# A change to a kernel

A Trainium2 kernel in raw Bass. Each change is traced through the code before it is run; then its result is given, and at the end why.

## The inputs

From the reference program:

~~~python
kernel_name = 'mk_decoder_preln_d4_seqx_r8_c445e1'
~~~

The reference program's inputs, by name, type and shape:

~~~text
x: float32 [32, 56, 128]
ctx_1024: float32 [32, 1500, 128]
mask_Bx1x1xS2_ff0: float32 [32, 1, 1, 1500]
L0_attn_key: float32 [2, 256, 128]
L0_attn_value: float32 [2, 256, 128]
L0_attn_in_proj_weight: float32 [384, 128]
L0_attn_out_proj_weight: float32 [128, 128]
L0_xattn_ln_m_w: float32 [128]
L0_xattn_ln_m_b: float32 [128]
L0_xattn_ln_l_w: float32 [128]
L0_xattn_ln_l_b: float32 [128]
L0_xattn_Wq: float32 [128, 512]
L0_xattn_Wkv: float32 [128, 1024]
L0_xattn_Wout: float32 [512, 128]
L0_ffn_Wr: float32 [8, 128]
L0_ffn_W1: float32 [8, 128, 512]
L0_ffn_b1: float32 [8, 512]
L0_ffn_Wo: float32 [512, 128]
L0_ffn_bo: float32 [128]
L0_ffn_gamma: float32 [128]
L0_ffn_beta: float32 [128]
L1_attn_time_maa_x: float32 [128]
L1_attn_time_maa_w: float32 [128]
L1_attn_time_maa_k: float32 [128]
L1_attn_time_maa_v: float32 [128]
L1_attn_time_maa_r: float32 [128]
L1_attn_time_maa_g: float32 [128]
L1_attn_time_maa_w1: float32 [128, 160]
L1_attn_time_maa_w2: float32 [5, 32, 128]
L1_attn_time_decay: float32 [128]
L1_attn_time_decay_w1: float32 [128, 64]
L1_attn_time_decay_w2: float32 [64, 128]
L1_attn_time_faaaa: float32 [2, 64]
L1_attn_Wr: float32 [128, 128]
L1_attn_Wk: float32 [128, 128]
L1_attn_Wv: float32 [128, 128]
L1_attn_Wg: float32 [128, 128]
L1_attn_Wo: float32 [128, 128]
L1_attn_ln_w: float32 [128]
L1_attn_ln_b: float32 [128]
L1_xattn_Wq: float32 [128, 128]
L1_xattn_bq: float32 [128]
L1_xattn_Wkv: float32 [128, 256]
L1_xattn_bkv: float32 [256]
L1_xattn_Wp: float32 [128, 128]
L1_xattn_bp: float32 [128]
L1_ffn_centroids: float32 [8, 128]
L1_ffn_ln_g: float32 [8, 128]
L1_ffn_ln_b: float32 [8, 128]
L1_ffn_w1: float32 [8, 128, 512]
L1_ffn_b1: float32 [8, 512]
L1_ffn_w2: float32 [8, 512, 128]
L1_ffn_b2: float32 [8, 128]
L2_attn_W_dt: float32 [128, 128]
L2_attn_b_dt: float32 [128]
L2_attn_W_B: float32 [16, 128]
L2_attn_W_C: float32 [16, 128]
L2_attn_A_log: float32 [128, 16]
L2_attn_D: float32 [128]
L2_xattn_w_cq: float32 [128]
L2_xattn_b_cq: float32 []
L2_xattn_w_c: float32 [128]
L2_xattn_b_c: float32 []
L2_xattn_w_q: float32 [128]
L2_xattn_b_q: float32 []
L2_xattn_W_l: float32 [128, 512]
L2_xattn_b_l: float32 [128]
L2_ffn_ln1_weight: float32 [128]
L2_ffn_ln1_bias: float32 [128]
L2_ffn_ln2_weight: float32 [128]
L2_ffn_ln2_bias: float32 [128]
L2_ffn_qkv_weight: float32 [192, 128]
L2_ffn_proj_weight: float32 [128, 128]
L2_ffn_router_weight: float32 [8, 128]
L2_ffn_moe_w1: float32 [8, 128, 256]
L2_ffn_moe_w2: float32 [8, 256, 128]
L3_attn_norm_scale: float32 [128]
L3_attn_wq: float32 [128, 16, 64]
L3_attn_wk: float32 [128, 16, 64]
L3_attn_wv: float32 [128, 16, 64]
L3_attn_w_out: float32 [16, 64, 128]
L3_attn_b_out: float32 [128]
L3_xattn_W: float32 [128, 256]
L3_xattn_b: float32 [128]
L3_ffn_w_gate: float32 [128, 16]
L3_ffn_w_noise: float32 [128, 16]
L3_ffn_W1: float32 [16, 128, 256]
L3_ffn_b1: float32 [16, 256]
L3_ffn_W2: float32 [16, 256, 128]
L3_ffn_b2: float32 [16, 128]
~~~

## The kernel

This version passes the check below. Parts that the changes do not touch are left out, as marked.

~~~python
from contextlib import ExitStack, contextmanager
import numpy as np
import concourse.bass as bass
from concourse import mybir
F32 = mybir.dt.float32
ALU = mybir.AluOpType
ACT = mybir.ActivationFunctionType
AX = mybir.AxisListType
BATCH, SEQ, D = 32, 56, 128
PAIRS = BATCH // 2
PT = 2 * SEQ
TOK = BATCH * SEQ
GROUP = 4
GT = GROUP * PT
CTX, TILES = 1500, 12
TP = CTX // TILES
BANKC = 4 * TP
# ... lines 18 to 24 left out
        def sb(label, shape):
            return es.enter_context(nc.sbuf_tensor(f"{name}_{label}", shape, F32))
# ... lines 27 to 31 left out
def bc(ap, shape):
    return ap.to_broadcast(shape)
# ... lines 34 to 38 left out
def normalise(nc, g, name, rounds, gain=None, shift=None):
    x, h_n, h_t, sq, ident, half = g["x"], g["h_n"], g["h_t"], g["sq"], g["ident"], g["half"]
    full = [PT, PAIRS, D]
    with stage(nc, name, "loaded summed mean centred squared sumsq var rstd normed turned copied") as (s, sb, ps):
        sums, mean, ssq, var, rstd = (sb(f"s{k}", [PT, PAIRS]) for k in range(5))
        aff = sb("affine", [D, 2])
        turn = ps("turn", [D, 4, 512])
        with nc.Block() as block:
# ... lines 47 to 53 left out
            def _(v):
                for k, (kind, eps) in enumerate(rounds):
# ... lines 56 to 64 left out
                        v.tensor_tensor(h_n[:], src[:], bc(mean[:, :, None], full), ALU.subtract).then_inc(s["centred"], 1)
# ... lines 66 to 69 left out
                    v.tensor_scalar(var[:], ssq[:], 1.0 / D, eps, ALU.mult, ALU.add).then_inc(s["var"], 1)
                    v.wait_ge(s["rstd"], n)
                    v.tensor_tensor(h_n[:], src[:], bc(rstd[:, :, None], full), ALU.mult).then_inc(s["normed"], 1)
            @block.gpsimd
            def _(pool):
                for k in range(len(rounds)):
                    pool.wait_ge(s["var"], k + 1)
                    pool.tensor_tensor(rstd[:], var[:], half[0:PT, 0:PAIRS], ALU.pow).then_inc(s["rstd"], 1)
            @block.scalar
            def _(act):
                centred = 0
                for k, (kind, eps) in enumerate(rounds):
                    if kind == "layer":
                        centred += 1
                        act.wait_ge(s["centred"], centred)
# ... lines 85 to 93 left out
                for b in range(4):
                    act.wait_ge(s["turned"], b + 1)
                    act.activation(h_t[:, b * GT:(b + 1) * GT], turn[:, b, 0:GT], ACT.Identity,
                                   scale=aff[:, 0:1] if gain is not None else 1.0,
                                   bias=aff[:, 1:2] if shift is not None else 0.0).then_inc(s["copied"], 1)
# ... lines 99 to 105 left out
HEADS = 16
# ... lines 107 to 118 left out
def softmax_vector(v, s, n, R, scores, mask, pr, mx, ls, rl):
# ... lines 120 to 124 left out
    v.tensor_reduce(mx, pr, AX.X, ALU.max).then_inc(s["rowmax"], 1)
    v.wait_ge(s["rowmax"], n)
    v.tensor_tensor(pr, pr, bc(mx[:, :, None], full), ALU.subtract).then_inc(s["shifted"], 1)
    v.wait_ge(s["probs"], n)
    v.tensor_reduce(ls, pr, AX.X, ALU.add).then_inc(s["rowsum"], 1)
    v.wait_ge(s["rowsum"], n)
    v.reciprocal(rl, ls).then_inc(s["inverse"], 1)
def turn_probs(pe, s, n, R, scores, pr, ident):
    pe.wait_ge(s["probs"], n)
    for h in range(HEADS):
        mm = pe.transpose(scores[0:R, h // 4, (h % 4) * R:(h % 4 + 1) * R], pr[:, h, :], ident[0:R, 0:R])
    mm.then_inc(s["turned"], 1)
def narrow_attention(nc, g, name, R, count, src, mask, scale, wqkv, wo_add, order=None):
    ident, h_t, x = g["ident"], g["h_t"], g["x"]
    last = "o_copied" if order else "done"
    names = ("loaded projected evacuated staged_q staged_k staged_h v_ready v_copied scores masked rowmax shifted "
             "probs rowsum inverse turned pt_act pt_vec pv o_ready o_turned o_copied out_ready done out2 added")
    with stage(nc, name, names) as (s, sb, ps):
# ... lines 143 to 145 left out
        pr = sb("pr", [R, HEADS, R]); pt = sb("pt", [R, HEADS, R]); on = sb("on", [R, D]); ot = sb("ot", [D, R])
        mx = sb("mx", [R, HEADS]); ls = sb("ls", [R, HEADS]); rl = sb("rl", [R, HEADS])
        o_t = sb("o_t", [D, TOK]) if order else None
        scores = ps("scores", [D, 4, 512]); pv = ps("pv", [D, 512]); mi = ps("mi", [D, 3, 512])
        with nc.Block() as block:
# ... lines 151 to 155 left out
            def _(pe):
# ... lines 157 to 164 left out
                with pe.Fori(0, count) as i:
# ... lines 166 to 176 left out
                    mm.then_inc(s["pv"], 1)
                    wait(pe, s, n, "o_ready")
                    pe.transpose(mi[:, 1, 0:R], on[:], ident[0:R, 0:R]).then_inc(s["o_turned"], 1)
# ... lines 180 to 182 left out
                if order:
                    pe.wait_ge(s["o_copied"], count)
                    for t in range(PAIRS):
# ... lines 186 to 189 left out
            def _(act):
                for b in range(8):
                    act.wait_ge(s["projected"], b + 1)
                    dst = (q_t if b < 4 else k_t)[:, (b % 4) * GT:(b % 4 + 1) * GT]
                    act.activation(dst, scores[:, b % 4, 0:GT], ACT.Copy, scale=scale if b < 4 else 1.0)\
# ... lines 195 to 197 left out
                with act.Fori(0, count) as i:
                    n = i + 1
                    act.wait_ge(s[last], i)
                    act.activation(src.fixed(hs), src.part(h_t, i), ACT.Copy).then_inc(s["staged_h"], 1)
                    act.activation(src.fixed(qs), src.part(q_t, i), ACT.Copy).then_inc(s["staged_q"], 1)
                    wait(act, s, n, "v_ready")
                    act.activation(vs[:], mi[0:R, 0, 0:D], ACT.Copy).then_inc(s["v_copied"], 1)
                    wait(act, s, n, "shifted")
                    act.activation(pr[:], pr[:], ACT.Exp).then_inc(s["probs"], 1)
                    wait(act, s, n, "turned")
                    act.activation(pt[:, 0:8, :].rearrange("k (a b) q -> k a (b q)", a=2), scores[0:R, 0:2, 0:4 * R], ACT.Copy)\
                        .then_inc(s["pt_act"], 1)
                    wait(act, s, n, "o_turned")
                    if order:
                        act.activation(order(o_t, i), mi[:, 1, 0:R].rearrange("d (b t) -> d b t", t=BATCH), ACT.Copy)\
                            .then_inc(s["o_copied"], 1)
                    else:
                        act.activation(ot[:], mi[:, 1, 0:R], ACT.Copy).then_inc(s["o_copied"], 1)
            @block.vector
            def _(v):
                v.wait_ge(s["evacuated"], 8)
                v.wait_ge(s["loaded"], 64)
                with v.Fori(0, count) as i:
                    n = i + 1
                    v.wait_ge(s[last], i)
                    v.tensor_tensor(src.heads(kb), src.all_heads(k_t, i), src.mask(hm), ALU.mult).then_inc(s["staged_k"], 1)
                    softmax_vector(v, s, n, R, scores, mk, pr[:], mx[:], ls[:], rl[:])
                    wait(v, s, n, "turned")
                    v.tensor_copy(pt[:, 8:16, :].rearrange("k (a b) q -> k a (b q)", a=2), scores[0:R, 2:4, 0:4 * R])\
                        .then_inc(s["pt_vec"], 1)
                    wait(v, s, n, "pv", "inverse")
                    v.tensor_tensor(on.rearrange("q (h e) -> q h e", h=HEADS), pv[0:R, 0:D].rearrange("q (h e) -> q h e", h=HEADS),
                                    bc(rl[:, :, None], [R, HEADS, 8]), ALU.mult).then_inc(s["o_ready"], 1)
# ... lines 231 to 237 left out
def l0_attention(nc, g, a):
    normalise(nc, g, "n0", [("layer", 1e-5)])
    narrow_attention(nc, g, "a0", PT, PAIRS, PairTokens, g["consts"]["causal_mask"], 8 ** -0.5,
                     a["L0_attn_in_proj_weight"], a["L0_attn_out_proj_weight"])
def rounds(eng, body):
    body(0)
    with eng.Fori(1, PAIRS - 1) as i:
        body(i)
    body(PAIRS - 1)
def l0_cross(nc, g, a):
    normalise(nc, g, "n1", [("layer", 1e-5), ("layer", 1e-5)], a["L0_xattn_ln_l_w"], a["L0_xattn_ln_l_b"])
    ident, ones, x, h_t, half = g["ident"], g["ones"], g["x"], g["h_t"], g["half"]
    QH, C, S = 8, 4, SEQ
    names = ("loaded negb heads heads_copied q_made q_act q_vec ctx0 ctx1 stats mv var rstd centred z_ready "
             "lat_ready q_ready turned freed0 freed1 scores max_ctx max_lat negmax probs sums inverse diag pl pv ol_copied mixed "
             "o_norm o_ready out_ready done")
    with stage(nc, "x0", names) as (s, sb, ps):
# ... lines 255 to 286 stand in the diff
                for dst, drm in ((wqt[:], a["L0_xattn_wq_t"]), (wkt[:], a["L0_xattn_wk_t"]), (wv[:], a["L0_xattn_wv"]), (wout[:], a["L0_xattn_wout"]),
                                 (ab[:, 0:1], a["L0_xattn_ln_m_w"]), (ab[:, 1:2], a["L0_xattn_ln_m_b"])):
                    sp.dma_start(dst, drm).then_inc(s["loaded"], 16)
                def body(i):
                    for j in range(2):
                        if not (isinstance(i, int) and i == 0):
                            sp.wait_ge(s["centred"], cnt(i, j, 1, -1))
                        sp.dma_start(cx[j][:], a["ctx"][bass.ds(i * 2 + j, 1), :, :, :].rearrange("o p t d -> (o p) t d")).then_inc(s[f"ctx{j}"], 16)
                rounds(sp, body)
            @block.tensor
            def _(pe):
                pe.wait_ge(s["loaded"], 96)
                for h in range(QH):
                    mm = pe.matmul(sc[:, h // 4, (h % 4) * D:(h % 4 + 1) * D], wqt[:, h, :], wkt[:, h, :], start=True, stop=True)
                mm.then_inc(s["heads"], 1)
                pe.wait_ge(s["heads_copied"], 1)
                for k in range(4 * QH):
                    if k >= 2:
                        pe.wait_ge(s["q_act" if k % 2 == 0 else "q_vec"], k // 2)
                    pe.matmul(sc[:, k % 2, 0:GT], mh[:, k // 4, :], h_t[:, (k % 4) * GT:(k % 4 + 1) * GT], start=True, stop=True)\
                        .then_inc(s["q_made"], 1)
# ... lines 308 to 332 stand in the diff
                    return mm
                def front(i, j, b):
                    def turn_context(bank):
                        for t in range(4):
                            mm = pe.transpose(bank[:, t * TP:(t + 1) * TP], z[j][:, 4 * b + t, :], ident[0:TP, 0:TP])
                        return mm
                    def latents(bank):
                        pe.transpose(bank[0:S, C * S:C * S + D], lt[j][:], ident[:])
                        for c in range(C):
                            mm = pe.matmul(bank[0:PT, c * S:(c + 1) * S], ql[j][:, 2 * c:2 * c + 2, :], lt[j][:], start=True, stop=True)
                        if j == 1 and not (isinstance(i, int) and i == 0):
                            mm = pair_out(i - 1, bank)
                        return mm
                    if b == 0:
                        pe.wait_ge(s["z_ready"], cnt(i, j, 1, 1))
                    if b < 3:
                        group(*front_group(i, j, b), turn_context)
                    else:
# ... lines 351 to 357 stand in the diff
                    elif not (isinstance(i, int) and i == 0 and j == 0):
                        if c == 0:
# ... lines 360 to 365 stand in the diff
                        if turned is not None and b < 2:
                            turned(b)
                    mm.then_inc(s["scores"], 1)
                def body(i):
                    for j in range(2):
                        first = isinstance(i, int) and i == 0 and j == 0
                        last = isinstance(i, int) and i == PAIRS - 1 and j == 1
                        before = (i, 0) if j else (i - 1, 1)
                        after = after_of(i, j)
# ... lines 375 to 433 stand in the diff
                act.wait_ge(s["heads"], 1)
                act.activation(mh.rearrange("k (a b) d -> k a (b d)", a=2), sc[:, 0:2, :], ACT.Copy, scale=64 ** -0.5).then_inc(s["heads_copied"], 1)
                for k in range(0, 4 * QH, 2):
                    act.wait_ge(s["q_made"], k + 1)
                    act.activation(q[:, k // 4, (k % 4) * GT:(k % 4 + 1) * GT], sc[:, 0, 0:GT], ACT.Copy).then_inc(s["q_act"], 1)
                act.wait_ge(s["q_act"], 2 * QH)
                act.wait_ge(s["q_vec"], 2 * QH)
                act.wait_ge(s["negb"], 1)
                def stage_queries(i, j):
                    cols = bass.ds((i * 2 + j) * S, S)
                    act.activation(lt[j][:], h_t[:, cols], ACT.Identity, bias=ab[:, 2:3]).then_inc(s["lat_ready"], 1)
                    act.activation(ql[j][:], q[:, :, cols], ACT.Copy)
                    act.activation(qz[j][:], q[:, :, cols], ACT.Identity, scale=ab[:, 0:1]).then_inc(s["q_ready"], 1)
                def shift_sums(i, j):
                    act.wait_ge(s["o_norm"], cnt(i, j, 1, 1))
                    act.activation(o1[:], o1[:], ACT.Identity, bias=ab[:, 1:2]).then_inc(s["o_ready"], 1)
                def exps(i, j, c):
# ... lines 451 to 468 stand in the diff
                    ins.then_inc(s["freed0"], 1)
                stage_queries(0, 0)
                front_copies(0, 0, 0)
                front_copies(0, 0, 2)
                exps(0, 0, 0)
                def body(i):
                    for j in range(2):
                        first = isinstance(i, int) and i == 0 and j == 0
# ... lines 477 to 520 stand in the diff
                v.wait_ge(s["loaded"], 96)
                v.tensor_scalar(ab[:, 2:3], ab[:, 1:2], -1.0, None, ALU.mult).then_inc(s["negb"], 1)
                for k in range(1, 4 * QH, 2):
                    v.wait_ge(s["q_made"], k + 1)
# ... lines 525 to 546 stand in the diff
                    v.tensor_tensor(x[:, i, :], turn[0:PT, bank, OUT:OUT + D], x[:, i, :], ALU.add).then_inc(s["done"], 1)
                def front_context(i, j):
                    group_ready(*front_group(i, j, 1))
                    v.tensor_copy(zt[:, BANKC:2 * BANKC], turn[:, 1, 0:BANKC]).then_inc(s["freed1"], 1)
                def front_latents(i, j):
                    group_ready(*front_group(i, j, 3))
# ... lines 553 to 561 stand in the diff
                    ins.then_inc(s["freed1"], 1)
                def maxima(i, j, c):
                    first = isinstance(i, int) and i == 0 and j == 0
                    v.wait_ge(s["scores"], cnt(i, j, C, c + 1))
                    if not (first and c < 2):
                        v.wait_ge(s["probs"], cnt(i, j, C, c - 1))
                    if not (first and c == 0):
                        v.wait_ge(s["negmax"], cnt(i, j, C, c))
# ... lines 570 to 581 stand in the diff
                def body(i):
                    for j in range(2):
                        first = isinstance(i, int) and i == 0 and j == 0
# ... lines 585 to 626 stand in the diff
ROUTE_STEPS = "r_logits r_max r_best r_order r_first r_picked "
def norm_vector(v, s, n, y, sq, st, size, eps):
    shape = list(y.shape)
    v.tensor_reduce(st[0], y, AX.X, ALU.add).then_inc(s["n_sum"], 1)
    wait(v, s, n, "n_sum")
    v.tensor_scalar(st[1], st[0], 1.0 / size, None, ALU.mult).then_inc(s["n_mean"], 1)
    wait(v, s, n, "n_mean")
    v.tensor_tensor(y, y, bc(st[1][:, :, None], shape), ALU.subtract).then_inc(s["n_centred"], 1)
# ... lines 635 to 637 left out
    v.tensor_reduce(st[2], sq, AX.X, ALU.add).then_inc(s["n_sumsq"], 1)
# ... lines 639 to 641 left out
    v.tensor_tensor(y, y, bc(st[4][:, :, None], shape), ALU.mult).then_inc(s["n_normed"], 1)
# ... lines 643 to 645 left out
def argmax_vector(v, s, n, p, value, top, rank, earlier, picked):
    shape = list(value.shape)
    v.tensor_reduce(top, value, AX.X, ALU.max).then_inc(s[p + "_max"], 1)
    wait(v, s, n, p + "_max")
    v.tensor_tensor(rank, value, bc(top[:, :, None], shape), ALU.is_equal).then_inc(s[p + "_best"], 1)
    wait(v, s, n, p + "_best")
    v.tensor_tensor(rank, rank, bc(earlier[0:shape[0], None, :], shape), ALU.mult).then_inc(s[p + "_order"], 1)
    wait(v, s, n, p + "_order")
    v.tensor_reduce(top, rank, AX.X, ALU.max).then_inc(s[p + "_first"], 1)
    wait(v, s, n, p + "_first")
    v.tensor_tensor(picked, rank, bc(top[:, :, None], shape), ALU.is_equal).then_inc(s[p + "_picked"], 1)
def l0_ffn(nc, g, a):
    normalise(nc, g, "n2", [("layer", 1e-5)])
    ident, x, h_n, h_t, C = g["ident"], g["x"], g["h_n"], g["h_t"], g["consts"]
    names = ("loaded staged picked_t mask_t spread masked inner gelu outer sum1 sum2 gained shifted done "
             + NORM_STEPS + ROUTE_STEPS)
    with stage(nc, "f0", names) as (s, sb, ps):
# ... lines 663 to 670 left out
        with nc.Block() as block:
# ... lines 672 to 679 left out
            def _(pe):
                pe.wait_ge(s["loaded"], 144)
                with pe.Fori(0, 4) as c:
# ... lines 683 to 688 left out
                    for t in range(GROUP):
                        mm = pe.transpose(spread[0:EXPERTS, 0, t * PT:(t + 1) * PT],
                                          oh[:, t, :], ident[0:PT, 0:PT])
# ... lines 692 to 709 left out
            def _(act):
                with act.Fori(0, 4) as c:
                    n = c + 1
                    act.wait_ge(s["done"], c)
                    act.activation(hs[:], h_t[:, bass.ts(c, GT)], ACT.Copy).then_inc(s["staged"], 1)
                    wait(act, s, n, "picked_t")
                    act.activation(oht[:], spread[0:EXPERTS, 0, 0:GT], ACT.Copy).then_inc(s["mask_t"], 1)
# ... lines 717 to 747 left out
def l1_attention(nc, g, a):
    normalise(nc, g, "n3", [("layer", 1e-5)])
    ident, x, h_t = g["ident"], g["x"], g["h_t"]
# ... lines 751 to 753 left out
    with stage(nc, "r1", names) as (s, sb, ps):
# ... lines 755 to 765 left out
        with nc.Block() as block:
# ... lines 767 to 775 left out
            def _(pe):
                pe.wait_ge(s["loaded"], 256)
                with pe.Fori(0, PAIRS) as i:
# ... lines 779 to 807 left out
                    pe.transpose(lo[:, 1, 0:PT], flat(y), ident[0:PT, 0:PT]).then_inc(s["y_turned"], 1)
# ... lines 809 to 834 left out
            def _(v):
# ... lines 836 to 839 left out
                with v.Fori(0, PAIRS) as i:
# ... lines 841 to 861 left out
                    for l, m in enumerate(HALVES):
                        shape = [D, 2, 64 // (2 * m), 2 * m]
# ... lines 864 to 895 left out
def l1_cross(nc, g, a):
    normalise(nc, g, "n4", [("layer", 1e-5)])
    ident, ones, x, h_t = g["ident"], g["ones"], g["x"], g["h_t"]
    C, S, KV = HEADS * SEQ // D, SEQ, 6
    TURNS = KV + 3 * C
# ... lines 901 to 903 left out
    with stage(nc, "x1", names) as (s, sb, ps):
# ... lines 905 to 907 left out
        pr = [sb(f"pr{k}", [D, CTX]) for k in range(3)]; pt = sb("pt", [TP, TILES, C * D])
        mx = sb("mx", [D, 2]); nm = sb("nm", [D, 2]); l = sb("l", [D, C]); rl = sb("rl", [D, C]); dg = sb("dg", [D, C * D])
        o1 = sb("o1", [D, 4, SEQ]); ub = sb("ub", [D, S]); ut = sb("ut", [D, PT]); acc = sb("acc", [PT, D])
        sc = ps("sc", [D, 6, 512]); turn = ps("turn", [D, 2, 512])
        oz, spread, out = sc[:, 3, :], sc[:, 4, :], sc[:, 5, :]
        def cnt(i, j, per, k):
            return i * (2 * per) + (j * per + k)
        with nc.Block() as block:
# ... lines 916 to 932 left out
            def _(pe):
# ... lines 934 to 937 left out
                def group(i, j, k, emit):
                    n = TURNS * j + k
                    if not (isinstance(i, int) and i == 0 and n < 2):
                        pe.wait_ge(s[f"freed{n % 2}"], i * TURNS + n // 2)
                    emit(turn[:, n % 2, :]).then_inc(s["turned"], 1)
                def copied(i, j, k):
                    n = TURNS * j + k
                    pe.wait_ge(s["freed0"], i * TURNS + (n + 1) // 2)
                    pe.wait_ge(s["freed1"], i * TURNS + n // 2)
# ... lines 947 to 949 left out
                def body(i):
                    for j in range(2):
                        first = isinstance(i, int) and i == 0 and j == 0
# ... lines 953 to 964 left out
                        def score(c, turned=None):
                            if c >= 2:
                                pe.wait_ge(s["masked"], cnt(i, j, C, c - 1))
                            elif c == 0 and not first:
                                pe.wait_ge(s["masked"], cnt(i, j, C, 0))
                            elif not first:
                                pe.wait_ge(s["oz_copied"], cnt(i, j, 1, 0))
                                pe.wait_ge(s["o_norm"], cnt(i, j, 1, 0))
                                if j == 0:
                                    pe.wait_ge(s["out_sum"], i)
                            for b in range(3):
                                mm = pe.matmul(sc[:, 3 * (c % 2) + b, 0:BANKC], qb[j].rearrange("d h t -> d (h t)")[:, c * D:(c + 1) * D],
                                               kt[:, b * BANKC:(b + 1) * BANKC], start=True, stop=True)
                                if turned is not None and b < 2:
                                    turn_group(turned, b)
                            mm.then_inc(s["scores"], 1)
                        def turn_group(c, b):
                            def tiles(bank):
                                for t in range(4):
                                    mm = pe.transpose(bank[0:TP, t * D:(t + 1) * D], pr[c % 3][:, (4 * b + t) * TP:(4 * b + t + 1) * TP], ident[:])
                                return mm
                            if b == 0:
                                pe.wait_ge(s["probs"], cnt(i, j, C, c + 1))
                            group(i, j, KV + 3 * c + b, tiles)
# ... lines 989 to 1013 left out
            def _(act):
# ... lines 1015 to 1018 left out
                def body(i):
                    for j in range(2):
                        first = isinstance(i, int) and i == 0 and j == 0
# ... lines 1022 to 1029 left out
                        def exps(c):
                            act.wait_ge(s["negmax"], cnt(i, j, C, c + 1))
                            if c == 0 and not first:
                                act.wait_ge(s["inverse"], cnt(i, j, 1, 0))
                            act.activation(pr[c % 3][:], pr[c % 3][:], ACT.Exp, bias=nm[:, c % 2:c % 2 + 1], accum_out=l[:, c:c + 1]).then_inc(s["probs"], 1)
# ... lines 1035 to 1058 left out
            def _(v):
# ... lines 1060 to 1066 left out
                def body(i):
                    for j in range(2):
                        first = isinstance(i, int) and i == 0 and j == 0
# ... lines 1070 to 1077 left out
                        def maxima(c):
                            v.wait_ge(s["scores"], cnt(i, j, C, c + 1))
                            if c == 0:
                                v.wait_ge(s[f"mask{j}"], i * 16 + 16)
                            if c >= 3:
                                v.wait_ge(s["turned"], cnt(i, j, TURNS, KV + 3 * (c - 2)))
                            elif not first:
                                v.wait_ge(s["turned"], cnt(i, j, TURNS, 0))
                            if not (first and c < 2):
                                v.wait_ge(s["probs"], cnt(i, j, C, c - 1))
                            apart(v)
                            v.tensor_tensor_reduce(pr[c % 3].rearrange("q (a b) -> q a b", a=3), sc[:, 3 * (c % 2):3 * (c % 2) + 3, 0:BANKC],
                                                   mk[j].rearrange("q (a b) -> q a b", a=3), 1.0, -3.0e38, ALU.add, ALU.max, mx[:, c % 2:c % 2 + 1])\
                                .then_inc(s["masked"], 1)
                            v.wait_ge(s["masked"], cnt(i, j, C, c + 1))
                            v.tensor_scalar(nm[:, c % 2:c % 2 + 1], mx[:, c % 2:c % 2 + 1], -1.0, None, ALU.mult).then_inc(s["negmax"], 1)
# ... lines 1094 to 1121 left out
def l1_ffn(nc, g, a):
    normalise(nc, g, "n5", [("layer", 1e-5)])
    ident, x, h_n, h_t, C = g["ident"], g["x"], g["h_n"], g["h_t"], g["consts"]
# ... lines 1125 to 1246 left out
def l2_attention(nc, g, a):
    normalise(nc, g, "n6", [("layer", 1e-5)])
    ident, x, h_t = g["ident"], g["x"], g["h_t"]
# ... lines 1250 to 1348 left out
def l2_cross(nc, g, a):
    normalise(nc, g, "n7", [("layer", 1e-5)])
    ident, ones, x, h_t, csum = g["ident"], g["ones"], g["x"], g["h_t"], g["ctx_sum"]
# ... lines 1352 to 1354 left out
    with stage(nc, "x2", names) as (s, sb, ps):
# ... lines 1356 to 1358 left out
        mx = sb("mx", [SEQ, 1]); nm = sb("nm", [SEQ, 1]); l = sb("l", [SEQ, 1]); il = sb("il", [SEQ, 1]); dg = sb("dg", [SEQ, SEQ])
        pvs = sb("pvs", [D, SEQ]); own = sb("own", [SEQ, 1]); row = sb("row", [1, SEQ]); r1 = sb("r1", [1, 4]); wc = sb("wc", [D, SEQ]); q2c = sb("q2c", [D, 1])
        acc = sb("acc", [PT, D])
        sc = ps("sc", [D, 3, 512]); turn = ps("turn", [D, 2, 512]); pv = ps("pv", [D, 512]); mi = ps("mi", [D, 512]); out = ps("out", [D, 512])
        with nc.Block() as block:
# ... lines 1364 to 1432 left out
            def _(v):
# ... lines 1434 to 1438 left out
                with v.Fori(0, PAIRS) as i:
                    for j in range(2):
# ... lines 1441 to 1469 left out
                        last = v.tensor_scalar(feat[:, 3, oc], feat[:, 0, oc], q2c[:, 0:1], None, ALU.mult)
# ... lines 1471 to 1476 left out
def l2_ffn(nc, g, a):
    ident, x, h_n, h_t, C = g["ident"], g["x"], g["h_n"], g["h_t"], g["consts"]
    with ExitStack() as es:
# ... lines 1480 to 1494 left out
        with stage(nc, "m2", names) as (s, sb, ps):
# ... lines 1496 to 1501 left out
            with nc.Block() as block:
# ... lines 1503 to 1547 left out
                def _(v):
                    v.wait_ge(s["loaded"], 64)
                    with v.Fori(0, 4) as c:
# ... lines 1551 to 1573 left out
                        for e in range(EXPERTS):
                            v.wait_ge(s["outer"], c * EXPERTS + (e + 1))
                            for t in range(GROUP):
                                part = outer[0:PT, e % 2, t * D:(t + 1) * D]
                                if e == 0:
                                    last = v.tensor_scalar(y[:, t, :], part, gt[:, t, e:e + 1], None, ALU.mult)
# ... lines 1580 to 1589 left out
def l3_attention(nc, g, a):
    normalise(nc, g, "n9", [("layer", 1e-5), ("rms", 1e-6)], a["L3_scale"])
    ident, x, h_t = g["ident"], g["x"], g["h_t"]
    names = ("loaded staged_h qk qk_copied v_ready v_copied scores masked rowmax shifted probs rowsum inverse turned "
             "pt_act pt_vec pv o_ready o_turned o_copied out_ready out_sum done")
    R, BLOCKS = PT, 8
# ... lines 1596 to 1598 left out
        pr = sb("pr", [R, HEADS, R]); pt = sb("pt", [R, HEADS, R]); on = sb("on", [R, 1024]); ot = sb("ot", [D, BLOCKS, R]); acc = sb("acc", [R, D])
        mx = sb("mx", [R, HEADS]); ls = sb("ls", [R, HEADS]); rl = sb("rl", [R, HEADS])
# ... lines 1601 to 1832 left out
        def sb(label, shape):
            return es.enter_context(nc.sbuf_tensor(label, shape, F32))
# ... lines 1835 to 1895 left out
~~~

## The check

Each version is built for the chip and then run in the instruction-level simulator with its race detector on. The run must end, and the outputs must be finite and agree with the reference within bounds. A version can fail by a data race, a semaphore race, a deadlock, NaN or inf, wrong values, a read of memory that it has not written, or a refusal by the build. The simulator fills memory that was never written with NaN and refuses most reads of bytes that still belong to an earlier tile.

## Change 1, to the kernel above

~~~diff
--- before.py
+++ after.py
@@ -255,32 +255,43 @@
         wqt = sb("wq_t", [64, QH, D]); wkt = sb("wk_t", [64, QH, D]); wv = sb("wv", [D, 512]); wout = sb("wout", [D, C, D])
         ab = sb("gain_shift", [D, 3]); mh = sb("heads", [D, QH, D]); q = sb("q", [D, QH, TOK])
         cx = [sb(f"ctx{j}", [TP, TILES, D]) for j in range(2)]; z = [sb(f"z{j}", [TP, TILES, D]) for j in range(2)]
-        bst = sb("bst", [TP, TILES, 6]); mv = sb("mv", [TP, TILES, 2]); rstd = sb("rstd", [TP, TILES, 1])
+        bst = sb("bst", [TP, TILES, 6]); mv = [sb(f"mv{j}", [TP, TILES, 2]) for j in range(2)]; rstd = sb("rstd", [TP, TILES, 1])
         zt = sb("z_t", [D, CTX]); lt = [sb(f"lat_t{j}", [D, S]) for j in range(2)]; ln = [sb(f"lat{j}", [S, D]) for j in range(2)]
         ql = [sb(f"q_lat{j}", [D, QH, S]) for j in range(2)]; qz = [sb(f"q_ctx{j}", [D, QH, S]) for j in range(2)]
-        pr = [sb(f"pr{k}", [PT, CTX + S]) for k in range(3)]; sl = sb("lat_scores", [PT, C, S]); pt = sb("pt", [TP, TILES, C * PT]); ptl = sb("ptl", [S, C * PT])
-        mx = sb("mx", [PT, 2]); nm = sb("nm", [PT, 2]); l = sb("l", [PT, C, 2]); ls = sb("ls", [PT, C]); rl = sb("rl", [PT, C])
+        pr = [sb(f"pr{k}", [PT, CTX + S]) for k in range(C)]; sl = [sb(f"lat_scores{j}", [PT, C, S]) for j in range(2)]; pt = sb("pt", [TP, TILES, C * PT]); ptl = sb("ptl", [S, C * PT])
+        mx = sb("mx", [PT, 2]); nm = sb("nm", [PT, 2]); l = [sb(f"l{j}", [PT, C, 2]) for j in range(2)]; ls = sb("ls", [PT, C]); rl = sb("rl", [PT, C])
         dg = sb("dg", [PT, C, PT]); ols = sb("ols", [D, C * PT]); o1 = sb("o1", [D, C * PT]); ut = sb("ut", [D, C, PT])
         sc = ps("sc", [D, 6, 512]); turn = ps("turn", [D, 2, 512])
         oz, ol, spread = (sc[:, b, :] for b in (3, 4, 5))
-        FRONT, CHUNKED = 4, 4 * C
-        TURNS = CHUNKED + FRONT + 2
+        FRONT = 4
+        TURNS = 4 * C + FRONT + 2
+        SHIFT = FRONT - 2
         OUT = C * S + D
         def cnt(i, j, per, k):
             return i * (2 * per) + (j * per + k)
+        def is_first(i, j):
+            return isinstance(i, int) and i == 0 and j == 0
+        def is_last(i, j):
+            return isinstance(i, int) and i == PAIRS - 1 and j == 1
+        def chunk_group(i, j, c, b):
+            if c == 0:
+                return (i, j, 2 + b if is_first(i, j) or b >= 2 else b)
+            return (i, j, 2 + 4 * c + b + (0 if c < 2 or is_last(i, j) else 2 if c == 2 else 4))
+        def front_group(i, j, b):
+            if is_first(i, j):
+                return (i, j, b - SHIFT)
+            return (*((i, 0) if j else (i - 1, 1)), (10, 11, 16, 17)[b])
+        def project_group(i, j, r):
+            return (i, j, 2 + 4 * C + r) if is_last(i, j) else (*after_of(i, j), 2 + r)
+        def after_of(i, j):
+            return (i, 1) if j == 0 else (i + 1, 0)
         def emitted(i, j, k):
-            return i * (2 * TURNS) + (FRONT + TURNS * j + k + 1)
+            return i * (2 * TURNS) + (SHIFT + TURNS * j + k + 1)
         def half_of(i, j, k):
-            n = FRONT + TURNS * j + k + 1
+            n = SHIFT + TURNS * j + k + 1
             return i * TURNS + (n + 1) // 2, i * TURNS + n // 2
-        def front_group(i, j, b):
-            if isinstance(i, int) and i == 0 and j == 0:
-                return 0, 0, b - FRONT
-            return (*((i, 0) if j else (i - 1, 1)), CHUNKED + b)
         def lat_scored(eng, i, j):
             eng.wait_ge(s["freed1"], half_of(*front_group(i, j, 3))[1])
-        def after_of(i, j):
-            return (i, 1) if j == 0 else (i + 1, 0)
         with nc.Block() as block:
             @block.sync
             def _(sp):
@@ -308,25 +319,21 @@
                 pe.wait_ge(s["q_act"], 2 * QH)
                 pe.wait_ge(s["q_vec"], 2 * QH)
                 def group(i, j, k, emit):
-                    bank = (FRONT + k) % 2
-                    if not (isinstance(i, int) and i == 0 and j == 0 and FRONT + k < 2):
+                    bank = (SHIFT + k) % 2
+                    if not (is_first(i, j) and SHIFT + k < 2):
                         pe.wait_ge(s[f"freed{bank}"], half_of(i, j, k - 2)[bank])
                     apart(pe)
                     emit(turn[:, bank, :]).then_inc(s["turned"], 1)
                 def copied(i, j, k):
-                    evens, odds = half_of(i, j, k)
-                    pe.wait_ge(s["freed0"], evens)
-                    pe.wait_ge(s["freed1"], odds)
-                def copied_one(i, j, k):
-                    bank = (FRONT + k) % 2
+                    bank = (SHIFT + k) % 2
                     pe.wait_ge(s[f"freed{bank}"], half_of(i, j, k)[bank])
-                def project(i, j, k, r):
+                def project(i, j, r):
                     def half_heads(bank):
                         for c in range(2 * r, 2 * r + 2):
                             mm = pe.matmul(bank[:, (c % 2) * PT:(c % 2 + 1) * PT], wv[:, c * D:(c + 1) * D], o1[:, c * PT:(c + 1) * PT], start=True, stop=True)
                         return mm
                     pe.wait_ge(s["o_ready"], cnt(i, j, 1, 1))
-                    group(i, j, k + r, half_heads)
+                    group(*project_group(i, j, r), half_heads)
                 def pair_out(i, bank):
                     for c in range(C):
                         mm = pe.matmul(bank[0:PT, OUT:OUT + D], ut[:, c, :], wout[:, c, :], start=(c == 0), stop=(c == C - 1))
@@ -351,7 +358,6 @@
                         pe.wait_ge(s["lat_ready"], cnt(i, j, 1, 1))
                         pe.wait_ge(s["q_ready"], cnt(i, j, 1, 1))
                         group(*front_group(i, j, 3), latents)
-                        copied(*front_group(i, j, 2))
                 def score(i, j, c, turned=None):
                     if c >= 2:
                         pe.wait_ge(s["probs"], cnt(i, j, C, c - 1))
@@ -360,6 +366,9 @@
                             pe.wait_ge(s["probs"], cnt(i, j, C, -1))
                         else:
                             pe.wait_ge(s["o_norm"], cnt(i, j, 1, 0))
+                    if c == 0:
+                        for b in (1, 2):
+                            copied(*front_group(i, j, b))
                     for b in range(3):
                         mm = pe.matmul(sc[0:PT, 3 * (c % 2) + b, 0:BANKC], qz[j][:, 2 * c:2 * c + 2, :], zt[:, b * BANKC:(b + 1) * BANKC],
                                        start=True, stop=True)
@@ -375,59 +384,59 @@
                         def turn_group(c, b):
                             def tiles(bank):
                                 if b == 3:
-                                    return pe.transpose(bank[0:S, 0:PT], pr[c % 3][:, CTX:CTX + S], ident[0:PT, 0:PT])
+                                    return pe.transpose(bank[0:S, 0:PT], pr[c][:, CTX:CTX + S], ident[0:PT, 0:PT])
                                 for t in range(4):
-                                    mm = pe.transpose(bank[0:TP, t * PT:(t + 1) * PT], pr[c % 3][:, (4 * b + t) * TP:(4 * b + t + 1) * TP], ident[0:PT, 0:PT])
+                                    mm = pe.transpose(bank[0:TP, t * PT:(t + 1) * PT], pr[c][:, (4 * b + t) * TP:(4 * b + t + 1) * TP], ident[0:PT, 0:PT])
                                 return mm
                             if b == 0:
                                 pe.wait_ge(s["probs"], cnt(i, j, C, c + 1))
-                            group(i, j, 4 * c + b, tiles)
+                            group(*chunk_group(i, j, c, b), tiles)
                         def sums(b, tiles):
                             if tiles[0] % 4 == 0:
-                                copied_one(i, j, 4 * (C - 1) + b)
+                                copied(*chunk_group(i, j, C - 1, b))
                             for t in tiles:
                                 mm = pe.matmul(oz[:, 0:C * PT], z[j][:, t, :], pt[:, t, :], start=(t == 0), stop=(t == TILES - 1))
                             return mm
-                        score(i, j, 1, None if first else lambda b: project(*before, TURNS - 2, b))
-                        turn_group(0, 0)
-                        turn_group(0, 1)
+                        def later(b):
+                            if not last:
+                                front(*after, b)
+                        if not first:
+                            turn_group(0, 0)
+                            turn_group(0, 1)
+                        score(i, j, 1, None if first else lambda b: project(*before, b))
+                        if first:
+                            turn_group(0, 0)
+                            turn_group(0, 1)
                         score(i, j, 2, lambda b: turn_group(0, 2 + b))
                         turn_group(1, 0)
                         turn_group(1, 1)
                         score(i, j, 3, lambda b: turn_group(1, 2 + b))
+                        later(0)
+                        later(1)
                         for b in range(4):
                             turn_group(2, b)
+                        later(2)
+                        later(3)
+                        if not last:
+                            score(*after, 0)
                         turn_group(3, 0)
                         turn_group(3, 1)
                         sums(0, (0, 1))
                         turn_group(3, 2)
                         sums(0, (2, 3))
                         turn_group(3, 3)
-                        sums(1, (4, 5))
-                        if not last:
-                            front(*after, 0)
-                        sums(1, (6, 7))
-                        if not last:
-                            front(*after, 1)
-                        sums(2, (8, 9))
-                        copied_one(i, j, 4 * C - 1)
+                        sums(1, (4, 5, 6, 7))
+                        copied(*chunk_group(i, j, C - 1, 3))
                         pe.matmul(ol[:, 0:C * PT], ln[j][:], ptl[:], start=True, stop=True).then_inc(s["pl"], 1)
-                        if not last:
-                            front(*after, 2)
                         pe.wait_ge(s["diag"], cnt(i, j, 1, 1))
                         pe.matmul(spread[:, 0:C * PT], ones[0:PT, :], dg[:], start=True, stop=True)
-                        mm = sums(2, (10, 11))
+                        mm = sums(2, (8, 9, 10, 11))
                         mm.then_inc(s["pv"], 1)
-                        if not last:
-                            front(*after, 3)
-                            score(*after, 0)
-                for b in range(FRONT):
-                    front(0, 0, b)
-                score(0, 0, 0)
                 rounds(pe, body)
                 for r in range(2):
-                    project(PAIRS - 1, 1, CHUNKED, r)
-                copied(PAIRS - 1, 1, CHUNKED + 1)
+                    project(PAIRS - 1, 1, r)
+                for r in range(2):
+                    copied(*project_group(PAIRS - 1, 1, r))
                 pair_out(PAIRS - 1, turn[:, 0, :]).then_inc(s["out_ready"], 1)
             @block.scalar
             def _(act):
@@ -451,18 +460,16 @@
                     act.wait_ge(s["negmax"], cnt(i, j, C, c + 1))
                     if c == 0:
                         lat_scored(act, i, j)
-                        if not (isinstance(i, int) and i == 0 and j == 0):
-                            act.wait_ge(s["sums"], cnt(i, j, 1, 0))
-                    act.activation(pr[c % 3][:, CTX:CTX + S], sl[:, c, :], ACT.Exp, bias=nm[:, c % 2:c % 2 + 1], accum_out=l[:, c, 1:2])
-                    act.activation(pr[c % 3][:, 0:CTX].rearrange("q (a b) -> q a b", a=3), sc[0:PT, 3 * (c % 2):3 * (c % 2) + 3, 0:BANKC], ACT.Exp,
-                                   bias=nm[:, c % 2:c % 2 + 1], accum_out=l[:, c, 0:1]).then_inc(s["probs"], 1)
+                    act.activation(pr[c][:, CTX:CTX + S], sl[j][:, c, :], ACT.Exp, bias=nm[:, c % 2:c % 2 + 1], accum_out=l[j][:, c, 1:2])
+                    act.activation(pr[c][:, 0:CTX].rearrange("q (a b) -> q a b", a=3), sc[0:PT, 3 * (c % 2):3 * (c % 2) + 3, 0:BANKC], ACT.Exp,
+                                   bias=nm[:, c % 2:c % 2 + 1], accum_out=l[j][:, c, 0:1]).then_inc(s["probs"], 1)
                 def group_ready(i, j, k):
                     act.wait_ge(s["turned"], emitted(i, j, k))
                 def front_copies(i, j, b):
                     group_ready(*front_group(i, j, b))
                     act.activation(zt[:, b * BANKC:(b + 1) * BANKC], turn[:, 0, 0:BANKC], ACT.Copy).then_inc(s["freed0"], 1)
-                def copy_heads(i, j, k):
-                    group_ready(i, j, k)
+                def copy_heads(i, j):
+                    group_ready(*project_group(i, j, 0))
                     for e in range(2):
                         ins = act.activation(ut[64 * e:64 * e + 64, 0:2, j * S:(j + 1) * S],
                                              turn[64 * e:64 * e + 64, 0, 0:2 * PT].rearrange("d (c t) -> d c t", c=2)[:, :, e * S:(e + 1) * S], ACT.Copy)
@@ -477,44 +484,53 @@
                         last = isinstance(i, int) and i == PAIRS - 1 and j == 1
                         before = (i, 0) if j else (i - 1, 1)
                         after = after_of(i, j)
-                        def copies(c):
-                            for b in (0, 2):
-                                group_ready(i, j, 4 * c + b)
-                                act.activation(pt[:, 4 * b:4 * b + 4, c * PT:(c + 1) * PT], turn[0:TP, 0, 0:4 * PT].rearrange("p (t q) -> p t q", t=4),
-                                               ACT.Copy).then_inc(s["freed0"], 1)
+                        def copy(c, b):
+                            group_ready(*chunk_group(i, j, c, b))
+                            act.activation(pt[:, 4 * b:4 * b + 4, c * PT:(c + 1) * PT], turn[0:TP, 0, 0:4 * PT].rearrange("p (t q) -> p t q", t=4),
+                                           ACT.Copy).then_inc(s["freed0"], 1)
+                        copy(0, 0)
                         exps(i, j, 1)
                         if not first:
-                            copy_heads(*before, TURNS - 2)
-                        copies(0)
+                            copy_heads(*before)
+                        copy(0, 2)
+                        copy(1, 0)
                         exps(i, j, 2)
-                        copies(1)
-                        exps(i, j, 3)
+                        copy(1, 2)
                         if not last:
                             stage_queries(*after)
-                        copies(2)
-                        copies(3)
+                            front_copies(*after, 0)
+                        copy(2, 0)
+                        exps(i, j, 3)
+                        copy(2, 2)
                         if not last:
-                            front_copies(*after, 0)
+                            front_copies(*after, 2)
+                        copy(3, 0)
+                        if not last:
+                            exps(*after, 0)
+                        copy(3, 2)
                         act.wait_ge(s["pl"], cnt(i, j, 1, 1))
                         act.activation(ols[:], ol[:, 0:C * PT], ACT.Copy).then_inc(s["ol_copied"], 1)
-                        if not last:
-                            front_copies(*after, 2)
                         shift_sums(i, j)
-                        if not last:
-                            exps(*after, 0)
                 rounds(act, body)
-                copy_heads(PAIRS - 1, 1, CHUNKED)
+                copy_heads(PAIRS - 1, 1)
             @block.gpsimd
             def _(pool):
+                shape = [TP, TILES, D]
                 def body(i):
                     for j in range(2):
                         pool.wait_ge(s["mv"], cnt(i, j, 1, 1))
-                        if not (isinstance(i, int) and i == 0 and j == 0):
+                        if not is_first(i, j):
                             pool.wait_ge(s["z_ready"], cnt(i, j, 1, 0))
                         apart(pool)
-                        pool.tensor_scalar(rstd[:], mv[:, :, 1:2], 1e-5, None, ALU.add).then_inc(s["var"], 1)
+                        pool.tensor_scalar(rstd[:], mv[j][:, :, 1:2], 1e-5, None, ALU.add).then_inc(s["var"], 1)
                         pool.wait_ge(s["var"], cnt(i, j, 1, 1))
                         pool.tensor_tensor(rstd[:], rstd[:], half[0:TP, 0:TILES].rearrange("p (t o) -> p t o", o=1), ALU.pow).then_inc(s["rstd"], 1)
+                        if not (isinstance(i, int) and i == 0):
+                            pool.wait_ge(s["pv"], cnt(i, j, 1, -1))
+                        pool.tensor_tensor(z[j][:], cx[j][:], bc(mv[j][:, :, 0:1], shape), ALU.subtract).then_inc(s["centred"], 1)
+                        pool.wait_ge(s["centred"], cnt(i, j, 1, 1))
+                        pool.wait_ge(s["rstd"], cnt(i, j, 1, 1))
+                        pool.tensor_tensor(z[j][:], z[j][:], bc(rstd[:], shape), ALU.mult).then_inc(s["z_ready"], 1)
                 rounds(pool, body)
             @block.vector
             def _(v):
@@ -525,22 +541,15 @@
                     v.tensor_copy(q[:, k // 4, (k % 4) * GT:(k % 4 + 1) * GT], sc[:, 1, 0:GT]).then_inc(s["q_vec"], 1)
                 def statistics(i, j):
                     v.wait_ge(s[f"ctx{j}"], i * 16 + 16)
+                    if not (isinstance(i, int) and i == 0):
+                        v.wait_ge(s["z_ready"], cnt(i, j, 1, -1))
                     for t in range(TILES):
                         v.bn_stats(bst[:, t, :], cx[j][:, t, :]).then_inc(s["stats"], 1)
                     v.wait_ge(s["stats"], cnt(i, j, TILES, TILES))
                     apart(v)
                     for t in range(TILES):
-                        ins = v.bn_aggr(mv[:, t, :], bst[:, t, :])
+                        ins = v.bn_aggr(mv[j][:, t, :], bst[:, t, :])
                     ins.then_inc(s["mv"], 1)
-                def norm_context(i, j):
-                    shape = [TP, TILES, D]
-                    v.wait_ge(s["mv"], cnt(i, j, 1, 1))
-                    if not (isinstance(i, int) and i == 0):
-                        v.wait_ge(s["pv"], cnt(i, j, 1, -1))
-                    v.tensor_tensor(z[j][:], cx[j][:], bc(mv[:, :, 0:1], shape), ALU.subtract).then_inc(s["centred"], 1)
-                    v.wait_ge(s["centred"], cnt(i, j, 1, 1))
-                    v.wait_ge(s["rstd"], cnt(i, j, 1, 1))
-                    v.tensor_tensor(z[j][:], z[j][:], bc(rstd[:], shape), ALU.mult).then_inc(s["z_ready"], 1)
                 def group_ready(i, j, k):
                     v.wait_ge(s["turned"], emitted(i, j, k))
                 def add_out(i, bank):
@@ -553,9 +562,9 @@
                     if j == 1 and not (isinstance(i, int) and i == 0):
                         add_out(i - 1, 1)
                     v.tensor_copy(ln[j][:], turn[0:S, 1, C * S:C * S + D])
-                    v.tensor_copy(sl[:], turn[0:PT, 1, 0:C * S].rearrange("q (c t) -> q c t", c=C)).then_inc(s["freed1"], 1)
-                def copy_heads(i, j, k):
-                    group_ready(i, j, k)
+                    v.tensor_copy(sl[j][:], turn[0:PT, 1, 0:C * S].rearrange("q (c t) -> q c t", c=C)).then_inc(s["freed1"], 1)
+                def copy_heads(i, j):
+                    group_ready(*project_group(i, j, 1))
                     for e in range(2):
                         ins = v.tensor_copy(ut[64 * e:64 * e + 64, 2:4, j * S:(j + 1) * S],
                                             turn[64 * e:64 * e + 64, 1, 0:2 * PT].rearrange("d (c t) -> d c t", c=2)[:, :, e * S:(e + 1) * S])
@@ -570,12 +579,12 @@
                     v.tensor_reduce(mx[:, 0:1], sc[0:PT, 3 * (c % 2):3 * (c % 2) + 3, 0:BANKC], AX.XY, ALU.max).then_inc(s["max_ctx"], 1)
                     if c == 0:
                         lat_scored(v, i, j)
-                    v.tensor_reduce(mx[:, 1:2], sl[:, c, :], AX.X, ALU.max).then_inc(s["max_lat"], 1)
+                    v.tensor_reduce(mx[:, 1:2], sl[j][:, c, :], AX.X, ALU.max).then_inc(s["max_lat"], 1)
                     v.wait_ge(s["max_ctx"], cnt(i, j, C, c + 1))
                     v.wait_ge(s["max_lat"], cnt(i, j, C, c + 1))
                     v.tensor_reduce(nm[:, c % 2:c % 2 + 1], mx[:], AX.X, ALU.max, negate=True).then_inc(s["negmax"], 1)
                 statistics(0, 0)
-                norm_context(0, 0)
+                statistics(0, 1)
                 front_context(0, 0)
                 front_latents(0, 0)
                 maxima(0, 0, 0)
@@ -585,42 +594,45 @@
                         last = isinstance(i, int) and i == PAIRS - 1 and j == 1
                         before = (i, 0) if j else (i - 1, 1)
                         after = after_of(i, j)
-                        def copies(c):
-                            group_ready(i, j, 4 * c + 1)
+                        def copy_context(c):
+                            group_ready(*chunk_group(i, j, c, 1))
                             v.tensor_copy(pt[:, 4:8, c * PT:(c + 1) * PT], turn[0:TP, 1, 0:4 * PT].rearrange("p (t q) -> p t q", t=4)).then_inc(s["freed1"], 1)
-                            group_ready(i, j, 4 * c + 3)
+                        def copy_latents(c):
+                            group_ready(*chunk_group(i, j, c, 3))
                             v.tensor_copy(ptl[:, c * PT:(c + 1) * PT], turn[0:S, 1, 0:PT]).then_inc(s["freed1"], 1)
+                        copy_context(0)
                         maxima(i, j, 1)
                         if not first:
-                            copy_heads(*before, TURNS - 1)
-                        copies(0)
+                            copy_heads(*before)
+                        copy_latents(0)
                         maxima(i, j, 2)
-                        if not last:
-                            statistics(*after)
-                        copies(1)
+                        copy_context(1)
+                        copy_latents(1)
                         maxima(i, j, 3)
                         if not last:
-                            norm_context(*after)
-                        copies(2)
-                        copies(3)
+                            front_context(*after)
+                        copy_context(2)
+                        copy_latents(2)
+                        if not last:
+                            front_latents(*after)
+                            maxima(*after, 0)
+                        copy_context(3)
+                        copy_latents(3)
                         v.wait_ge(s["probs"], cnt(i, j, C, C))
-                        v.tensor_reduce(ls[:], l[:], AX.X, ALU.add).then_inc(s["sums"], 1)
+                        v.tensor_reduce(ls[:], l[j][:], AX.X, ALU.add).then_inc(s["sums"], 1)
                         v.wait_ge(s["sums"], cnt(i, j, 1, 1))
                         v.reciprocal(rl[:], ls[:]).then_inc(s["inverse"], 1)
                         v.wait_ge(s["inverse"], cnt(i, j, 1, 1))
                         v.tensor_tensor(dg[:], bc(ident[0:PT, None, 0:PT], [PT, C, PT]), bc(rl[:, :, None], [PT, C, PT]), ALU.mult).then_inc(s["diag"], 1)
-                        if not last:
-                            front_context(*after)
+                        if not last and not is_last(*after):
+                            statistics(*after_of(*after))
                         v.wait_ge(s["ol_copied"], cnt(i, j, 1, 1))
                         v.wait_ge(s["pv"], cnt(i, j, 1, 1))
                         v.scalar_tensor_tensor(o1[:], oz[:, 0:C * PT], ab[:, 0:1], ols[:], ALU.mult, ALU.add).then_inc(s["mixed"], 1)
                         v.wait_ge(s["mixed"], cnt(i, j, 1, 1))
                         v.tensor_tensor(o1[:], o1[:], spread[:, 0:C * PT], ALU.mult).then_inc(s["o_norm"], 1)
-                        if not last:
-                            front_latents(*after)
-                            maxima(*after, 0)
                 rounds(v, body)
-                copy_heads(PAIRS - 1, 1, CHUNKED + 1)
+                copy_heads(PAIRS - 1, 1)
                 v.wait_ge(s["out_ready"], 1)
                 add_out(PAIRS - 1, 0)
 NORM_STEPS = "n_sum n_mean n_centred n_squared n_sumsq n_var n_rstd n_normed "
~~~

### Trace

1. The diff, in order.
 - Buffers: `mv`, `sl` and `l` become pairs by `j`. `pr` grows from 3 to `C` = 4 tiles. `FRONT` = 4, `SHIFT` = 2, `TURNS` = 4*4+4+2 = 22. `is_first`, `is_last`, `chunk_group` and `project_group` are added, and `front_group` is renumbered.
 - PE helpers: `group` and `copied` use `SHIFT`, and `copied` waits for one bank. `project` takes its number from `project_group`.
 - `front` loses a `copied`; `score` gains two at c == 0.
 - PE body: fronts and the next score 0 move earlier. The lines after the body `for b in range(FRONT): front(0, 0, b)` and `score(0, 0, 0)` are removed.
 - ACT: `exps` drops the `sums` wait, and the copies are reordered.
 - Pool: takes over the subtraction and multiplication that make `z`; `norm_context` leaves Vector.
 - Vector: `statistics` runs two contexts ahead, copies are split, and the order is new.

2. Space. One more `pr` tile is 1556 * 4 = 6224 bytes per partition. The second `mv` is 96, the second `sl` 896, the second `l` 32. Growth is about 7.1 KiB. The total cannot be formed, because the global tensors are left out.

3. Numbering of groups in a middle trip. For context (i, j) the PE body emits chunk 0 b 0,1 as k = 0,1, then `project(*before, 0..1)` as k = 2,3 of (i, j). Chunk 0 b 2,3 follow with no shift for c = 0: `2 + b if is_first(i, j) or b >= 2`, so 4,5. Chunk 1 is 2+4+b = 6..9. Fronts 0,1 are 10,11. Chunk 2 is 2+8+b+2 = 12..15. Fronts 2,3 are 16,17. Chunk 3 is 2+12+b+4 = 18..21. The 22 numbers 0..21 appear once each, in emission order. Bank is (2+k)%2, so even k use bank 0, which ACT frees, and odd k use bank 1, which Vector frees. The steady state is consistent.

4. Last context. Chunk 0 is 0,1 then 4,5, projections 2,3, chunk 1 6..9, chunk 2 10..13, chunk 3 14..17 (no shift when `is_last`), final projections 2+16+r = 18,19. This closes too.

5. First context. `front_group(0, 0, b)` gives k = -2, -1, 0, 1. `chunk_group` for c = 0 gives 2+b = 2..5, then 6..9 and the rest as in step 3. So the first four numbers, counts 1..4 of `turned` by `emitted(0, 0, k)` = 2+k+1, belong to `front(0, 0, 0..3)`. Which line emits them?

6. Every call of `front` on PE in the new version: the only one is in `later(b)`, `front(*after, b)`, under `if not last`. From body(0) with j = 0, `after` is (0, 1). No trip has (0, 0) as its `after`: j = 0 gives (i, 1), and j = 1 gives (i+1, 0) with i+1 >= 1. The loop that called `front(0, 0, b)` is a removed line. Could an unprinted line hold it? The lines from `def front` to `after = after_of(i, j)` are printed or in the hunks, and the hunk at 375 is continuous to `rounds(pe, body)` and on to `@block.scalar`. Its 33 context lines plus 26 added lines make the 59 in its header, so nothing is hidden. The same holds for `score(0, 0, 0)`: the added call is `score(*after, 0)`, so it never serves (0, 0).

7. PE by hand from the preamble. After `q_act` and `q_vec` reach 16, `rounds(pe, body)` enters body(0), j = 0, first = True. `if not first` skips. `score(0, 0, 1, None)` runs: c = 1 is not >= 2, the `elif` is false for (0, 0), and `if c == 0` is false. No wait stands before its three matmuls reading `qz[0]` and `zt` into sc banks 3, 4 and 5. It increments `scores` to 1. Then `turn_group(0, 0)` waits on `pe.wait_ge(s["probs"], cnt(0, 0, 4, 1))`, that is `probs` >= 1.

8. ACT by hand. `stage_queries(0, 0)` runs, then `front_copies(0, 0, 0)`, which waits for `turned` >= emitted(0, 0, -2) = 1. `turned` is incremented only inside `group`, and PE has called no `group`: its first is the one behind the `probs` wait. `probs` is incremented only in `exps`, and `exps(0, 0, 0)` stands after this copy on ACT's queue. PE therefore waits for ACT and ACT for PE. Neither count can move.

9. Can Vector or Pool break the cycle? Vector, after both `statistics`, calls `front_context(0, 0)`: `turned` >= emitted(0, 0, -1) = 2, never reached. Pool increments only `var`, `rstd`, `centred` and `z_ready`, and none of them releases the two waits. `sp` raises only `loaded` and the `ctx` counts. The cycle holds on every schedule.

10. A side effect of step 7: that score reads `zt`, whose only writers are the front copies, all behind the same stall, so the operand has not been made. It also reads `qz[0]`, which `stage_queries(0, 0)` writes on ACT with no wait between. That is an unordered pair, and a read of an operand nobody produced in this stage. Whether these are reported before the stall depends on when the tool stops; the stall itself does not depend on the data.

11. Remaining places, briefly. Pool reads `cx[j]`, `mv[j]`, `rstd` and writes `z[j]`, all in SBUF; the Trainium skill's PSUM page bars Pool from PSUM, and no operand here lies there. The wait on `pv` before `z[j]` is rewritten moved with the block. `mv[j]` is rewritten by `statistics` after `z_ready` of the context two back, `cnt(i, j, 1, -1)`, which covers the Pool reads. `cx[j]` is refilled after `centred`, now Pool's increment on the instruction that reads it last. The dropped `sums` wait in `exps` is covered because `l[j]` alternates, and ACT's `exps(*after, 0)` writes the other `l`.

12. `sl[j]`, rewritten by `front_latents` for the context two ahead, was last read by `exps(i, j, 3)`; PE emits front 3 of a later context behind `probs` waits of a whole context between, so that reuse closes.

13. Weighing. The steady schedule is well numbered, but the prologue that filled counts 1 to 4 of `turned` is gone. The unproduced operands of `score(0, 0, 1)` and the unordered `qz[0]` pair come early; the mutual wait of PE on `probs` and ACT on `turned` is certain on every schedule and stops the run in the first context. The forecast is a hang, with the early reads as the next possibility.

Verdict before the run: it deadlocks (chance of passing: 3 in 100).

### Result

The version read memory that it had not written, or went out of bounds.

~~~text
RuntimeError: Attempt to read data for sbuf tensor x0_q_ctx0 (id: 65) accessed memory that's uninitialized
~~~

## Trying a fix

Steps 5 to 7 and 10 found this fault. The message's `x0_q_ctx0` is `qz[0]`, read by `score(0, 0, 1)` ahead of `stage_queries(0, 0)`. The removed prologue must return: it alone emits groups -2 to 1 and score 0, behind the `z_ready`, `lat_ready`, `q_ready` and `freed` waits.

~~~diff
--- before.py
+++ after.py
@@ -433,4 +433,7 @@
                         mm = sums(2, (8, 9, 10, 11))
                         mm.then_inc(s["pv"], 1)
+                for b in range(FRONT):
+                    front(0, 0, b)
+                score(0, 0, 0)
                 rounds(pe, body)
                 for r in range(2):
~~~

The four fronts emit `turned` counts 1 to 4, and front 3 waits for `q_ready` before any score reads `qz[0]`. `score(0, 0, 0)` waits for `freed1` >= 1 and `freed0` >= 2, so `zt` is complete. The first chunk then starts at group 2, as numbered. The new risk is a fault hidden until now: `statistics(0, 1)` rewrites `bst` behind `statistics(0, 0)` with no wait on `mv`, only queue order. The steady order closes by count, so passing is likely. Chance of passing: 82 in 100.

The patched version failed with a data race.

~~~text
RaceCondition: Single-core race (core 0)
WRITE(x0_bst) without proper synchronization with prior op READ(x0_bst) which is DVE instruction #194, but this WRITE is only synchronized with DVE instructions through #193.
Prior Instruction I-2197 : DVE BNStatsAggregate out=[dt.float32@x0_mv0_set:[[24, 125], [1, 2]]] in=[dt.float32@x0_bst_set:[[72, 125], [1, 6]]] 
Current Instruction I-2210 : DVE BNStats wait:S[x0_ctx1]>=16 out=[dt.float32@x0_bst_set:[[72, 125], [1, 6]]] in=[dt.float32@x0_ctx1_set:[[1536, 125], [1, 128]]]  update:S[x0_stats]++1
~~~

### A second try, on top of the first

The uninitialised read is gone; a fault that it hid now shows, in Vector's prologue. The message names a `bn_stats` write of `x0_bst` that waits only for `x0_ctx1` >= 16, against a `bn_aggr` read with output `x0_mv0`, DVE instruction #194, while the write is ordered only through #193. That is `statistics(0, 1)` directly behind `statistics(0, 0)`: the last self-wait, `stats` >= 12, covers the `bn_stats` and not the later `bn_aggr`. The removed `norm_context` waited for `mv` on Vector; change 1 put nothing in its place, and its `z_ready` wait is skipped for i == 0. The repair must order each rewrite of the single `bst` after the preceding context's aggregation. A wait for `mv` >= `cnt(i, j, 1, 0)` inside `statistics` does so for every call and also separates successive `mv` increments.

~~~diff
--- before.py
+++ after.py
@@ -545,4 +545,6 @@
                 def statistics(i, j):
                     v.wait_ge(s[f"ctx{j}"], i * 16 + 16)
+                    if not is_first(i, j):
+                        v.wait_ge(s["mv"], cnt(i, j, 1, 0))
                     if not (isinstance(i, int) and i == 0):
                         v.wait_ge(s["z_ready"], cnt(i, j, 1, -1))
~~~

For (0, 1) the wait is `mv` >= 1, reached by the increment on the last `bn_aggr` of (0, 0), which stands earlier on Vector's own queue, so it cannot deadlock. Later calls wait for 2i + j, one increment per earlier context. In the loop `front_context(*after)` already implies that count through `z_ready` and `turned`. No space is added. The remaining risk is another hidden race among the reordered copies; the printed reuse chains of `pr`, `sl`, `l` and `zt` close. Chance of passing: 84 in 100.

The patched version passed the check.

The run confirms that both patches together pass; the patched version was not run on a chip. The run of the first try showed the prologue ending the early read, and the run of the second that the `mv` wait ends the `bst` race. In the loop the wait repeats an order that `front_context(*after)` already implies; in the prologue it supplies the missing one. No printed line shows another place to mend.

## Why change 1 failed

The deciding rule is the stated check: unwritten memory may as a rule not be read. Before the change the prologue's front and score lines protected the operand. The second rule comes from the race detector's message: between Vector's own compute instructions too, a rewrite must be ordered after the last read, by a wait that covers that read directly or through other waits or by an explicit drain, and the wait in the removed `norm_context` did this.

A chip would be harmed by the missing prologue: by the code, the matmul would take stale bytes, and PE and ACT would then wait on each other (not run).

The trace in hindsight. Steps 5 to 8 found the missing prologue, and step 10 named the exact read: `qz[0]`, "with no wait between". The wrong step is 13, prepared by step 10's "depends on when the tool stops". It ranked the stall first because it is "certain on every schedule", and took the read only as the next possibility.

The printed order shows otherwise. In `body`, `score(i, j, 1, ...)` precedes `turn_group(0, 0)` for the first context, so the matmul is issued before the `probs` wait that closes the cycle. By step 8 `zt` can never be written by then, so an unwritten read is certain too. The check refuses such a read as it happens, while a hang shows only once nothing can move.

The stall of steps 7 to 9 follows from the code but was not run. The patched version does not have it, because the restored fronts raise `turned` first. The counts in steps 2 to 6 hold on a recount.

Step 11 went through the remaining places without `bst`. The run of the first try reported it: `statistics(0, 1)` followed `statistics(0, 0)` with no wait on `mv`. The first try had named that missing wait as a risk and still called passing likely.

To carry over. When a reordering drops a prologue, list what the first consumer left on that queue reads and which waits precede it. If it reads an unwritten operand ahead of the wait that closes a deadlock, forecast the uninitialized read. When a block moves to another engine, list the waits that leave the old queue with it, and check what each buffer reuse there still has.
